# A change to a kernel

A Trainium2 kernel in raw Bass. Each change is traced through the code before it is run; then its result is given, and at the end why.

## The inputs

The reference program's inputs, by name, type and shape:

~~~text
L0_attn_x: float32 [32, 512, 256]
L0_attn_ln1_w: float32 [256]
L0_attn_ln1_b: float32 [256]
L0_attn_ln2_w: float32 [256]
L0_attn_ln2_b: float32 [256]
L0_attn_q_w: float32 [256, 256]
L0_attn_q_b: float32 [256]
L0_attn_k_w: float32 [256, 256]
L0_attn_k_b: float32 [256]
L0_attn_v_w: float32 [256, 256]
L0_attn_v_b: float32 [256]
L0_attn_o_w: float32 [256, 256]
L0_attn_o_b: float32 [256]
L0_attn_in_proj_w: float32 [256, 1024]
L0_attn_conv_w: float32 [512, 4]
L0_attn_conv_b: float32 [512]
L0_attn_x_proj_w: float32 [512, 48]
L0_attn_dt_w: float32 [16, 512]
L0_attn_dt_b: float32 [512]
L0_attn_A_log: float32 [512, 16]
L0_attn_D_param: float32 [512]
L0_attn_ssm_out_w: float32 [512, 256]
L0_attn_mix_weight: float32 [256]
L0_attn_ffn_w1: float32 [256, 1024]
L0_attn_ffn_b1: float32 [1024]
L0_attn_ffn_w2: float32 [1024, 256]
L0_attn_ffn_b2: float32 [256]
L0_ffn_base_w: float32 [256, 256]
L0_ffn_base_b: float32 [256]
L0_ffn_lora_A: float32 [8, 256, 16]
L0_ffn_lora_B: float32 [8, 16, 256]
L0_ffn_router_w: float32 [8, 256]
L0_ffn_router_b: float32 [8]
L0_c: float32 [32, 256]
L0_wmod: float32 [256, 1536]
~~~

## The kernel

This version passes the check below. Parts that the changes do not touch are left out, as marked.

~~~python
from contextlib import ExitStack
import concourse.bass as bass
from concourse import mybir
ALU = mybir.AluOpType
ACT = mybir.ActivationFunctionType
F32 = mybir.dt.float32
BF16 = mybir.dt.bfloat16
AX_X = mybir.AxisListType.X
B, L, D = 32, 512, 256
P = 128
TB = L // P
KT = D // P
H, HD = 16, 16
G = 4
NG = H // G
DI = 2 * D
J = DI // P
N = 16
R = 16
K_CONV = 4
FF = 4 * D
FT = FF // P
E, LR = 8, 16
EPS = 1e-5
LORA_SCALE = 2.0
SOFTPLUS_CAP = 80.0
JP = 2
UNITS = N * J // JP
BANKS = 3
RING = 4
AR = 4
BC_SLOTS = 4
ACT_LEAD = 2
POOL_LEAD = 1
PE_LAG = 2
PE_START = 3
Q_PART = [0, 0, 1, 1, 0, 2]
K_PART = [0, 1, 0, 1, 2, 0]
TERMS = len(Q_PART)
PV_LAG = 2
QK_ROWS = TERMS * HD
MASKED = -1e30
FIN = ["gate", "yt0", "yt1", "yt2", "yt3", "sso0", "sso1", "l2s", "l2a", "h2t0", "h2t1",
       "f1_0", "f1_1", "f1_2", "f1_3", "f1_4", "f1_5", "f1_6", "f1_7", "gelu", "f2_0", "f2_1",
       "x2", "l3a", "h3t0", "h3t1", "route", "route2", "lora", "axt", "out0", "out1", "put"]
Z = ["z0", "z1", "z2", "z3", "zsilu", "v0", "v1"]
ATT = (["ld0", "mx0a", "mx0b", "mx0c", "mt0", "ld1", "mx1a", "mx1b", "mx1c", "mt1"]
       + [f"st0_{k}" for k in range(TB)] + ["on0", "ld2", "mx2a", "mx2b", "mx2c", "mt2"]
       + [f"st1_{k}" for k in range(TB)] + ["on1", "ld3", "mx3a", "mx3b", "mx3c", "mt3"]
       + [f"st2_{k}" for k in range(TB)] + ["on2"]
       + [f"st3_{k}" for k in range(TB)] + ["on3", "ot0", "ot1", "op0", "op1"])
PREP = ["load", "l0s", "l0a", "l1a", "xt0", "xt1", "qk0", "qk1", "qk2", "qk3",
        "xs0", "xs1", "xs2", "xs3", "xsilu", "xp", "dt0", "dt1", "dt2", "dt3", "sp", "u"]
class Signal:
    def __init__(self, sem, per):
        self.sem, self.per = sem, per
class Batch:
    def __init__(self, reg, off):
        self.reg, self.off = reg, off
    @property
    def index(self):
        return self.off if self.reg is None else self.reg * 2 + self.off
    def next(self, n=1):
        return Batch(self.reg, self.off + n)
    def at(self, signal, n=None):
        n = signal.per if n is None else n
        fixed = self.off * signal.per + n
        return fixed if self.reg is None else self.reg * (2 * signal.per) + fixed
    def wait(self, engine, signal, n=None):
        engine.wait_ge(signal.sem, self.at(signal, n))
    def wait_last(self, engine, signal, n=None):
        n = signal.per if n is None else n
        if self.reg is None and self.off == 0:
            return
        engine.wait_ge(signal.sem, self.next(-1).at(signal, n))
class Bank:
    def __init__(self):
        self.last = None
    def fill(self, pe, b, freed_by, n):
        if self.last is not None:
            before, signal, count = self.last
            before.wait(pe, signal, count)
        self.last = b, freed_by, n
    def into_loop(self, reg):
        b, signal, n = self.last
        self.last = Batch(reg, b.off), signal, n
        self.entry = b.off, signal, n
    def out_of_loop(self, turns):
        b, signal, n = self.last
        assert self.entry == (b.off - 2, signal, n)
        self.last = Batch(None, b.off + turns - 2), signal, n
def adaln_block(nc: bass.Bass, d, out):
    ctx = ExitStack()
    with ctx:
        def sb(name, shape, dt=F32):
            return ctx.enter_context(nc.sbuf_tensor(name, shape, dt))
        def pb(name):
            return ctx.enter_context(nc.psum_tensor(name, [P, 512], F32))
        def sem(name):
            return ctx.enter_context(nc.semaphore(name))
        def sig(name, per):
            return Signal(sem(name), per)
        def dram(name, shape, dt=F32):
            return nc.dram_tensor(name, shape, dt).ap()
# ... lines 105 to 125 left out
        A = sb("A", [P, J, N])
# ... lines 127 to 155 left out
        def stats_tiles(name):
            return (sb(name + "_st", [P, TB, 6]), sb(name + "_mv", [P, TB, 2]), sb(name + "_rs", [P, TB]))
        lns = [stats_tiles(f"ln{n}") for n in range(4)]
        REGION = 8704
        region = sb("region", [P, REGION])
        at = [0]
        def view(words, dt=F32):
            v = region[:, at[0]:at[0] + words]
            at[0] += words
            assert at[0] <= REGION
            return v if dt == F32 else v.bitcast(dt)
# ... lines 167 to 170 left out
        probs = view(G * L).rearrange("p (h t) -> p h t", h=G)
# ... lines 172 to 174 left out
        at[0] = 0
# ... lines 176 to 183 left out
        at[0] = 0
# ... lines 185 to 200 left out
        mx = sb("mx", [P, 2, 16])
# ... lines 202 to 210 left out
        pM = [pb(f"pM{m}") for m in range(BANKS)]
# ... lines 212 to 240 left out
        t_ps, p_exp, pv_ok = sig("t_ps", H * TB), sig("p_exp", H * TB), sig("pv_ok", H * TB)
# ... lines 242 to 256 left out
        def last_of_attention(b, eng):
            b.wait(eng, op_ps)
        def drive(eng, unit, step, banks=(), before=None, after=None):
            def turn(b, first, last):
                for k, names in enumerate(SCHEDULE):
                    unit(b, k, first, last)
                    for name in names:
                        if name in FIN_SET:
                            if not first:
                                step(name, b.next(-1))
                        elif name in PREP_SET:
                            if not last:
                                step(name, b.next(1))
                        else:
                            step(name, b)
            for name in PREP:
                step(name, Batch(None, 0))
            if before:
                before(Batch(None, 0))
            turn(Batch(None, 0), True, False)
            with eng.Fori(0, (B - 2) // 2) as i:
                for bank in banks:
                    bank.into_loop(i)
                turn(Batch(i, 1), False, False)
                turn(Batch(i, 2), False, False)
            for bank in banks:
                bank.out_of_loop(B - 2)
            turn(Batch(None, B - 1), False, True)
            if after:
                after(Batch(None, B - 1))
            for name in FIN:
                step(name, Batch(None, B - 1))
        def parity(b):
            return b.off % 2
        @block.sync
        def _(sp):
            n_loads = [0]
            def load(dst, src):
                n_loads[0] += 1
                sp.dma_start(dst, src).then_inc(w_loaded, 16)
# ... lines 297 to 336 left out
            def bc_row(b, n):
                g = n // BC_SLOTS
                slot = n % BC_SLOTS
                if n >= BC_SLOTS:
                    last = (n - BC_SLOTS + 1) * J // JP
                    b.wait(sp, b_ok, last)
                    b.wait(sp, p_ok, last)
                else:
                    row = N - (N - slot - 1) % BC_SLOTS - 1
# ... lines 346 to 350 left out
                sp.dma_start(bc[:, slot], src.partition_broadcast(P)).then_inc(bc_in[slot], 16)
            def unit(b, k, first, last):
                if k == 0:
                    for n in range(BC_SLOTS - 1):
                        bc_row(b, n)
                elif k % (J // JP) == 0:
                    n = k // (J // JP) + BC_SLOTS - 2
                    if n < N:
                        bc_row(b, n)
            def step(name, b):
# ... lines 361 to 377 left out
                elif name[:2] == "ld":
# ... lines 379 to 385 left out
                    for op, tiles, parts in ((0, Qs, Q_PART), (1, Ks, K_PART)):
                        for c, part in enumerate(parts):
                            src = qk_d[b.index, op, part].rearrange("(h r) t -> r h t", r=HD)[:, g * G:(g + 1) * G, :]
                            sp.dma_start(tiles[s][c * HD:(c + 1) * HD], src).then_inc(qks_in[s].sem, 16)
                    sp.dma_start(Ks[s][QK_ROWS:QK_ROWS + 2], ones_d).then_inc(qks_in[s].sem, 16)
                elif name[:2] == "mt":
                    g = int(name[2])
                    b.wait(sp, mr_ok, 2 * g + 2)
                    for part in range(2):
                        dst = Qs[g % 2][QK_ROWS + part:QK_ROWS + part + 1].rearrange("o h (q p) -> o (h q) p", p=P)
                        sp.dma_start(dst, mrow[:, part, :]).then_inc(mrow_in.sem, 16)
                elif name == "ot0":
                    b.wait_last(sp, x2_ok, 1)
# ... lines 399 to 419 left out
        def _(pool):
            count = [0]
            def link(ins):
                count[0] += 1
                ins.then_inc(pool_c, 1)
                pool.wait_ge(pool_c, count[0])
# ... lines 426 to 438 left out
            def rstd(b, n):
                b.wait(pool, mv[n])
                nc.gpsimd.tensor_tensor(lns[n][2][:], lns[n][1][:, :, 1], eps4[:], ALU.add).then_inc(ve[n].sem, 1)
                b.wait(pool, ve[n])
                nc.gpsimd.tensor_tensor(lns[n][2][:], lns[n][2][:], mhalf4[:], ALU.pow).then_inc(rs[n].sem, 1)
            def row(ap):
                return ap.unsqueeze(1).broadcast_to([P, TB, D])
            def unit(b, k, first, last):
                if k < UNITS - POOL_LEAD:
                    fill_state(b, k + POOL_LEAD)
                elif not last:
                    fill_state(b.next(1), k + POOL_LEAD - UNITS)
            def start(b):
                for k in range(POOL_LEAD):
                    fill_state(b, k)
            def fill_state(b, k):
# ... lines 455 to 457 left out
                if jp == 0:
                    slot = n % BC_SLOTS
                    per = len(range(slot, N, BC_SLOTS))
                    b.wait(pool, Signal(bc_in[slot], 16 * per), 16 * (n // BC_SLOTS + 1))
                if k >= RING:
                    b.wait(pool, y_ok, k - RING + 1)
                else:
                    b.wait_last(pool, y_ok, UNITS + k - RING + 1)
                par = parity(b)
                nc.gpsimd.tensor_tensor(state[:, k % RING], us[:, par, jp * JP:(jp + 1) * JP, :],
                                        bc[:, n % BC_SLOTS, 0, :].unsqueeze(1).broadcast_to([P, JP, L]),
                                        ALU.mult).then_inc(b_ok.sem, 1)
            def step(name, b):
                if name == "l0s":
                    rstd(b, 0)
                elif name == "l0a":
                    b.wait(pool, n0)
                    b.wait(pool, moda_in)
                    b.wait_last(pool, xt_ps)
                    nc.gpsimd.tensor_tensor(ht[:], xt[:], row(mod_a[:, 1, :]), ALU.mult).then_inc(h_made.sem, 1)
                    b.wait(pool, h_made, 1)
                    nc.gpsimd.tensor_tensor(ht[:], ht[:], row(mod_a[:, 0, :]), ALU.add).then_inc(h_made.sem, 1)
                    b.wait(pool, h_made, 2)
                    nc.gpsimd.tensor_tensor(xt[:], ht[:], row(ob_row[:]), ALU.add).then_inc(h_made.sem, 1)
                elif name == "l1a":
                    rstd(b, 1)
                elif name == "u":
                    par = parity(b)
                    b.wait(pool, dt_ok)
                    nc.gpsimd.tensor_tensor(us[:, par], dts[:, par], xc[:], ALU.mult).then_inc(u_ok.sem, 1)
                elif name == "l2s":
                    rstd(b, 2)
                elif name == "f1_0":
                    b.wait(pool, n2)
                    nc.gpsimd.tensor_tensor(x1[:], x1[:], row(f2b_row[:]), ALU.add).then_inc(x1b.sem, 1)
                elif name == "x2":
                    b.wait(pool, r_ok)
                    b.wait(pool, modg_in)
                    b.wait(pool, xr_in)
                    nc.gpsimd.tensor_tensor(nrm, x1[:], row(mod_g[:, 0, :]), ALU.mult).then_inc(x2_ok.sem, 1)
                    b.wait(pool, x2_ok, 1)
                    nc.gpsimd.tensor_tensor(xr, xr, nrm, ALU.add).then_inc(x2_ok.sem, 1)
                elif name == "l3a":
                    rstd(b, 3)
                elif name == "put":
                    b.wait(pool, o_sum)
                    nc.gpsimd.tensor_tensor(nrm, nrm, row(mod_g[:, 1, :]), ALU.mult).then_inc(o_gb.sem, 1)
                    b.wait(pool, o_gb)
                    nc.gpsimd.tensor_tensor(nrm, nrm, xr, ALU.add).then_inc(o_fin.sem, 1)
            pool.wait_ge(built, BUILT)
            drive(pool, unit, step, before=start)
        @block.scalar
        def _(act):
            act.wait_ge(w_loaded, 16 * N_LOADS)
            act.activation(alpha, alpha, ACT.Sigmoid).then_inc(act_c, 1)
            act.activation(A[:], A[:], ACT.Exp).then_inc(act_c, 1)
            act.activation(c_raw, c_raw, ACT.Silu).then_inc(act_c, 1)
            act.wait_ge(act_c, 3)
            act.activation(A[:], A[:], ACT.Copy, scale=-1.0).then_inc(act_c, 1)
            act.wait_ge(built, BUILT)
            act.wait_ge(act_c, 4)
            def unit(b, k, first, last):
                if k < UNITS - ACT_LEAD:
                    decays(b, k + ACT_LEAD)
                elif not last:
                    decays(b.next(1), k + ACT_LEAD - UNITS)
            def start(b):
                for k in range(ACT_LEAD):
                    decays(b, k)
            def decays(b, k):
# ... lines 528 to 533 left out
                else:
                    b.wait_last(act, s_ok, UNITS + k - AR + 1)
                for jj in range(JP):
                    j = jp * JP + jj
                    act.activation(decay[:, k % AR, jj, 1:L], dts[:, par, j, 1:L], ACT.Exp,
                                   scale=A[:, j, n:n + 1]).then_inc(a_ok.sem, 1)
            def step(name, b):
                if name[:2] == "xt":
# ... lines 542 to 560 left out
                elif name[0] == "v":
                    n = int(name[1])
                    b.wait(act, v_ps, n + 1)
                    b.wait_last(act, pv_ok)
                    act.activation(vt[:, 2 * n:2 * n + 2, :, 0:HD],
                                   pM[bank_of(name, 0)][:].rearrange("p (t h r) -> p t h r", t=2, h=H),
                                   ACT.Copy).then_inc(v_ok.sem, 1)
                elif name[:3] in ("xs0", "xs1", "xs2", "xs3"):
                    j = int(name[2])
                    b.wait(act, xs_ps, j + 1)
                    b.wait_last(act, d_done)
                    act.activation(xc[:, j], pM[bank_of(name, 0)][:], ACT.Identity, scale=conv_w[:, j, K_CONV - 1:K_CONV],
                                   bias=conv_b[:, j:j + 1]).then_inc(xs_a.sem, 1)
                elif name == "xsilu":
                    b.wait(act, xs_c)
                    act.activation(xc[:], xc[:], ACT.Silu).then_inc(xc_ok.sem, 1)
                elif name == "xp":
                    b.wait(act, xp_ps)
                    b.wait(act, qk_s)
                    act.activation(dbc[:], pM[bank_of(name, 0)][:], ACT.Copy).then_inc(xp_ok.sem, 1)
                elif name[:2] == "dt":
                    j = int(name[2])
                    b.wait(act, dt_ps, j + 1)
                    if not (b.reg is None and b.off < 2):
                        b.next(-2).wait(act, b_ok)
                    act.activation(us[:, parity(b), j], pM[bank_of(name, 0)][:], ACT.Identity, bias=dt_b[:, j:j + 1])\
                       .then_inc(dt_x.sem, 1)
                elif name == "sp":
                    par = parity(b)
                    b.wait(act, dt_m)
                    act.activation(dts[:, par], dts[:, par], ACT.Exp).then_inc(dt_e.sem, 1)
                    b.wait(act, dt_e, 1)
                    act.activation(dts[:, par], dts[:, par], ACT.Ln, bias=1.0).then_inc(dt_e.sem, 1)
                elif name in ("z0", "z1", "z2", "z3"):
                    n = int(name[1])
                    b.wait(act, z_ps, n + 1)
                    b.wait_last(act, yt_ps)
                    act.activation(zs[:, n], pM[bank_of(name, 0)][:], ACT.Copy).then_inc(z_raw.sem, 1)
                elif name == "zsilu":
                    b.wait(act, z_raw)
                    act.activation(zs[:], zs[:], ACT.Silu).then_inc(z_ok.sem, 1)
                elif name[:2] == "st":
                    g, kb = int(name[2]), int(name[4])
                    for h in range(G):
                        e = (g * TB + kb) * G + h
                        n = L - kb * P
                        b.wait(act, t_ps, e + 1)
                        if e >= G:
                            b.wait(act, pv_ok, e - G + 1)
                        else:
                            b.wait_last(act, o_fin)
                        act.activation(probs[:, h, 0:n], pM[bank_of(name, h)][:, 0:n], ACT.Exp, scale=HD ** -0.5)\
                           .then_inc(p_exp.sem, 1)
                elif name[:2] == "on":
                    g = int(name[2])
                    b.wait(act, pv_ok, (g + 1) * G * TB)
                    if g:
                        b.wait(act, ot_ps, g)
                    else:
                        b.wait_last(act, o_fin)
                    act.activation(oT, pO[:], ACT.Copy).then_inc(o_ev.sem, 1)
                elif name[:2] == "ot":
                    k = int(name[2])
                    b.wait(act, at_ps, k + 1)
                    act.activation(aoT[:, k], pM[bank_of(name, 0)][:], ACT.Identity, bias=qkv_b[:, 2, k:k + 1])\
                       .then_inc(at_ok.sem, 1)
                elif name[:2] == "yt":
                    j = int(name[2])
                    b.wait(act, yt_ps, j + 1)
                    b.wait_last(act, so_ps)
                    act.activation(ygT[:, j], pM[bank_of(name, 0)][:], ACT.Copy).then_inc(yt_ok.sem, 1)
                elif name[:3] == "h2t":
                    k = int(name[3])
                    b.wait(act, h2_ps, k + 1)
                    act.activation(h2T[:, k], pM[bank_of(name, 0)][:], ACT.Identity, scale=ln2[:, 0, k:k + 1],
                                   bias=ln2[:, 1, k:k + 1]).then_inc(h2_ok.sem, 1)
                elif name[:3] == "f1_":
                    f = int(name[3])
                    b.wait(act, f1_ps, f + 1)
                    act.activation(gT[:, f], pM[bank_of(name, 0)][:], ACT.Identity, bias=f1_b[:, f:f + 1])\
                       .then_inc(f1_raw.sem, 1)
                elif name == "gelu":
# ... lines 643 to 650 left out
                elif name == "route2":
                    b.wait(act, rt_c)
                    act.activation(ew[:], lg[:], ACT.Exp).then_inc(ex_ok.sem, 1)
                elif name == "axt":
                    b.wait(act, axt_ps)
                    act.activation(axT, pM[bank_of(name, 0)][:], ACT.Copy).then_inc(axt_ok.sem, 1)
            drive(act, unit, step, before=start)
        @block.tensor
        def _(pe):
# ... lines 660 to 663 left out
            def done(ins, read_by):
                n_pe[0] += 1
                ins.then_inc(pe_c, 1)
                pe.wait_ge(dve_c, read_by)
# ... lines 668 to 688 left out
            banks = [Bank() for _ in range(BANKS)]
            def next_bank(name, i, b, freed_by, n):
                banks[bank_of(name, i)].fill(pe, b, freed_by, n)
                return pM[bank_of(name, i)]
            def skip_part(b):
                b.wait(pe, xd_ok)
                b.wait_last(pe, gated)
                for j in range(J):
                    for t in range(TB):
                        ins = pe.matmul(pY[t][:, j * P:(j + 1) * P], xc[:, j, t * P:(t + 1) * P], ident[:],
                                        is_transpose=True, start=(j == 0), stop=False, skip_group_check=True)
                ins.then_inc(d_done.sem, 1)
            def add(b, a):
                b.wait(pe, p_ok, a + 1)
                for jj in range(JP):
                    j = (a % (J // JP)) * JP + jj
                    for t in range(TB):
                        ins = pe.matmul(pY[t][:, j * P:(j + 1) * P], state[:, a % RING, jj, t * P:(t + 1) * P],
                                        ident[:], is_transpose=True, start=False,
                                        stop=(a >= UNITS - J // JP), skip_group_check=True)
                ins.then_inc(y_ok.sem, 1)
            def unit(b, k, first, last):
                if k < PE_LAG:
                    if not first:
                        add(b.next(-1), UNITS - PE_LAG + k)
                elif k == PE_START:
                    skip_part(b)
                    for a in range(PE_START - PE_LAG + 1):
                        add(b, a)
                elif k > PE_START:
                    add(b, k - PE_LAG)
            def finish(b):
                for a in range(UNITS - PE_LAG, UNITS):
                    add(b, a)
            def turned(name, src, sig_, b, freed_by, n):
                ps = next_bank(name, 0, b, freed_by, n)
                for t in range(TB):
                    ins = pe.transpose(ps[:, t * P:(t + 1) * P], src(t), ident[:])
                ins.then_inc(sig_.sem, 1)
            def probs_v(b, e):
                g, kb, h = e // (TB * G), e // G % TB, e % G
                if e % (TB * G) == 0:
                    b.wait(pe, v_ok)
                    if g:
                        b.wait(pe, o_ev, g)
                    else:
                        b.wait_last(pe, o_ev)
                b.wait(pe, p_exp, e + 1)
                pe.matmul(pO[32 * h:32 * h + HD + 1, kb * P:L], vt[:, kb, g * G + h, :],
                          probs[:, h, 0:L - kb * P], start=(kb == 0), stop=(kb == TB - 1),
                          skip_group_check=True).then_inc(pv_ok.sem, 1)
            def step(name, b):
# ... lines 741 to 779 left out
                elif name in ("z0", "z1", "z2", "z3"):
# ... lines 781 to 786 left out
                    ins.then_inc(z_ps.sem, 1)
                elif name[:2] == "mx":
                    g = int(name[2])
                    q, kk = Qs[g % 2], Ks[g % 2]
                    if name[3] == "a":
                        b.wait(pe, qks_in[g % 2], (g // 2 + 1) * (2 * TERMS + 1) * 16)
                    for i, e in enumerate(MAX_PART[name[3]]):
                        qb, heads = MAX_FILLS[e]
                        n = (qb + 1) * P
                        ps = next_bank(name, i, b, mx_ok, 11 * g + e + 1)
                        for s, h in enumerate(heads):
                            pe.matmul(ps[:, s * n:(s + 1) * n], q[0:QK_ROWS, h, qb * P:(qb + 1) * P],
                                      kk[0:QK_ROWS, h, 0:n], start=True, stop=False, skip_group_check=True)
                            ins = pe.matmul(ps[:, (s + 1) * n - P:(s + 1) * n], identb[:], mask_qk[:],
                                            start=False, stop=True, skip_group_check=True)
                        ins.then_inc(s_ps.sem, 1)
                elif name[:2] == "mt":
                    g = int(name[2])
                    b.wait(pe, nm_ok, g + 1)
                    ps = next_bank(name, 0, b, mr_ok, 2 * g + 2)
                    pe.transpose(ps[0:16, 0:P], nmx[:], ident[:]).then_inc(s_ps.sem, 1)
                elif name[:2] == "st":
                    g, kb = int(name[2]), int(name[4])
                    q, kk = Qs[g % 2], Ks[g % 2]
                    if kb == 0:
                        b.wait(pe, mrow_in, 32 * (g + 1))
                    for h in range(G):
                        e = (g * TB + kb) * G + h
                        n = L - kb * P
                        ps = next_bank(name, h, b, p_exp, e + 1)
                        pe.matmul(ps[:, 0:n], kk[0:QK_ROWS + 2, h, kb * P:(kb + 1) * P],
                                  q[0:QK_ROWS + 2, h, kb * P:L], start=True, stop=False, skip_group_check=True)
                        pe.matmul(ps[:, 0:P], mask_qk[:], identb[:], start=False, stop=True,
                                  skip_group_check=True).then_inc(t_ps.sem, 1)
                        if kb * G + h >= PV_LAG:
                            probs_v(b, e - PV_LAG)
                    if kb == TB - 1:
                        for late in range(PV_LAG):
                            probs_v(b, e - PV_LAG + 1 + late)
                elif name[:2] == "on":
                    g = int(name[2])
                    b.wait(pe, o_ev, g + 1)
                    turned(name, lambda t: oT[:, t * P:(t + 1) * P], ot_ps, b, on_ok, g + 1)
                elif name[:2] == "ot":
                    k = int(name[2])
                    b.wait(pe, on_ok)
                    turned(name, lambda t: otok[:, t, k * P:(k + 1) * P], at_ps, b, at_ok, k + 1)
                elif name[:2] == "op":
                    n = int(name[2])
                    b.wait(pe, at_ok)
                    ps = next_bank(name, 0, b, x1p_ok, n + 1)
                    for t in range(2):
                        for k in range(KT):
# ... lines 840 to 846 left out
                elif name[:3] == "sso":
                    n = int(name[3])
                    b.wait(pe, yt_ok)
                    ps = next_bank(name, 0, b, x1_ok, n + 1)
                    for t in range(2):
                        for j in range(J):
# ... lines 853 to 911 left out
        def _(dve):
            count = [0]
            def link(ins):
                count[0] += 1
                ins.then_inc(dve_c, 1)
                dve.wait_ge(dve_c, count[0])
# ... lines 918 to 954 left out
            def stats(b, n, src):
                st, mvt, _ = lns[n]
                for t in range(TB):
                    v.bn_stats(st[:, t, :], src[:, t, :]).then_inc(bn[n].sem, 1)
                b.wait(dve, bn[n])
                v.memset(held[:], 0.0)
                for t in range(TB):
                    v.bn_aggr(mvt[:, t, :], st[:, t, :]).then_inc(mv[n].sem, 1)
            def normalise(b, n, dst, src, sig_):
                _, mvt, rst = lns[n]
                b.wait(dve, rs[n])
                for t in range(TB):
                    v.tensor_scalar(dst[:, t, :], src[:, t, :], mvt[:, t, 0:1], rst[:, t:t + 1],
                                    ALU.subtract, ALU.mult).then_inc(sig_.sem, 1)
            def times_c(b, k):
                n = k // (J // JP)
                b.wait(dve, s_ok, k + 1)
                v.tensor_tensor(state[:, k % RING], state[:, k % RING],
                                bc[:, n % BC_SLOTS, 1, :].unsqueeze(1).broadcast_to([P, JP, L]),
                                ALU.mult).then_inc(p_ok.sem, 1)
            def unit(b, k, first, last):
                b.wait(dve, a_ok, JP * (k + 1))
                b.wait(dve, b_ok, k + 1)
                v.tensor_tensor_scan(state[:, k % RING].rearrange("p j t -> p (j t)"),
                                     decay[:, k % AR].rearrange("p j t -> p (j t)"),
                                     state[:, k % RING].rearrange("p j t -> p (j t)"),
                                     0.0, ALU.mult, ALU.add).then_inc(s_ok.sem, 1)
                if k:
                    times_c(b, k - 1)
                if k == UNITS - 1:
                    times_c(b, k)
            def step(name, b):
                if name == "l0s":
                    b.wait(dve, x_in)
                    stats(b, 0, xt)
                elif name == "l0a":
                    normalise(b, 0, xt, xt, n0)
                elif name == "l1a":
                    b.wait(dve, h_made, 2)
                    stats(b, 1, ht)
                    b.wait(dve, h_made)
                    normalise(b, 1, ht, ht, n1)
                elif name[:2] == "qk":
                    n = int(name[2])
                    b.wait(dve, qk_f, n + 1)
                    if n:
                        b.wait(dve, qk_out, 16 * n)
                    else:
                        b.wait_last(dve, qk_out)
                    v.tensor_copy(qkp[:, 0], qkf[:]).then_inc(qk_s.sem, 1)
# ... lines 1005 to 1009 left out
                    v.tensor_tensor(qkp[:, 2], qkf[:], qkp[:, 1], ALU.subtract).then_inc(qk_s.sem, 1)
                elif name in ("xs0", "xs1", "xs2", "xs3"):
                    j = int(name[2])
                    b.wait(dve, xs_a, j + 1)
                    for s in range(1, K_CONV):
                        if s > 1:
                            b.wait(dve, xs_c, 3 * j + s - 1)
                        v.scalar_tensor_tensor(
                            out=xc[:, j, s:L], in0=pM[bank_of(name, 0)][:, 0:L - s],
                            scalar=conv_w[:, j, K_CONV - 1 - s:K_CONV - s], in1=xc[:, j, s:L],
                            op0=ALU.mult, op1=ALU.add).then_inc(xs_c.sem, 1)
                elif name == "sp":
                    par = parity(b)
                    b.wait(dve, dt_x)
                    v.tensor_scalar(dts[:, par], us[:, par], SOFTPLUS_CAP, None, ALU.min).then_inc(dt_m.sem, 1)
                    b.wait(dve, dt_e)
                    v.tensor_tensor(dts[:, par], dts[:, par], us[:, par], ALU.max).then_inc(dt_ok.sem, 1)
                elif name == "u":
                    b.wait(dve, u_ok)
                    for j in range(J):
                        v.tensor_scalar(xc[:, j], xc[:, j], D_par[:, j:j + 1], None, ALU.mult).then_inc(xd_ok.sem, 1)
                elif name[:2] == "mx":
                    g = int(name[2])
                    if name[3] == "a" and g:
                        b.wait(dve, nm_ok, g)
                    mxv = mx[:, g % 2].rearrange("p (h q) -> p h q", q=TB)
                    for i, e in enumerate(MAX_PART[name[3]]):
                        qb, heads = MAX_FILLS[e]
                        n = (qb + 1) * P
                        b.wait(dve, s_ps, 12 * g + e + 1)
                        v.tensor_reduce(mxv[:, heads[0]:heads[-1] + 1, qb],
                                        pM[bank_of(name, i)][:, 0:len(heads) * n].rearrange("p (h k) -> p h k", k=n),
                                        AX_X, ALU.max).then_inc(mx_ok.sem, 1)
                    if name[3] == "c":
                        b.wait(dve, mx_ok, 11 * (g + 1))
                        if g:
                            b.wait(dve, s_ps, 12 * g)
                        else:
                            b.wait_last(dve, s_ps)
                        v.tensor_scalar(nmx[:], mx[:, g % 2], -1.0, None, ALU.mult).then_inc(nm_ok.sem, 1)
                elif name[:2] == "mt":
                    g = int(name[2])
                    b.wait(dve, s_ps, 12 * g + 12)
                    if g:
                        b.wait(dve, mrow_in, 32 * g)
                    else:
                        b.wait_last(dve, mrow_in)
                    pS = pM[bank_of(name, 0)]
                    v.tensor_copy(mrow[:, 0], pS[0:16, 0:P]).then_inc(mr_ok.sem, 1)
                    b.wait(dve, mr_ok, 2 * g + 1)
                    v.tensor_tensor(mrow[:, 1], pS[0:16, 0:P], mrow[:, 0], ALU.subtract)\
                     .then_inc(mr_ok.sem, 1)
                elif name[:2] == "on":
                    g = int(name[2])
                    ps = pM[bank_of(name, 0)][:].rearrange("p (t h r) -> p t h r", t=TB, r=32)
                    b.wait(dve, ot_ps, g + 1)
                    if g:
                        b.wait(dve, on_ok, g)
                    v.reciprocal(rden[:], ps[:, :, :, HD]).then_inc(rd_ok.sem, 1)
                    b.wait(dve, rd_ok, g + 1)
                    v.tensor_tensor(otok[:, :, g * G * HD:(g + 1) * G * HD].rearrange("p t (h r) -> p t h r", r=HD),
                                    ps[:, :, :, 0:HD], rden[:].unsqueeze(3).broadcast_to([P, TB, G, HD]),
                                    ALU.mult).then_inc(on_ok.sem, 1)
                elif name[:2] == "op":
# ... lines 1074 to 1076 left out
                    v.tensor_tensor(x1[:, 2 * n:2 * n + 2], x1[:, 2 * n:2 * n + 2],
                                    pM[bank_of(name, 0)][:].rearrange("p (t f) -> p t f", t=2), ALU.add)\
                     .then_inc(x1p_ok.sem, 1)
                elif name == "gate":
                    b.wait(dve, y_ok)
                    b.wait(dve, z_ok)
                    for t in range(TB):
                        v.tensor_tensor(zs[:, t], zs[:, t], pY[t][:], ALU.mult).then_inc(gated.sem, 1)
                elif name[:3] == "sso":
# ... lines 1086 to 1088 left out
                    v.tensor_tensor(x1[:, 2 * n:2 * n + 2], x1[:, 2 * n:2 * n + 2],
                                    pM[bank_of(name, 0)][:].rearrange("p (t f) -> p t f", t=2), ALU.add)\
                     .then_inc(x1_ok.sem, 1)
                elif name == "l2s":
                    b.wait(dve, x1_ok)
                    stats(b, 2, x1)
                elif name == "l2a":
                    last_of_attention(b, dve)
                    b.wait_last(dve, out_done)
                    normalise(b, 2, nrm, x1, n2)
                elif name[:3] == "f2_":
                    n = int(name[3])
                    b.wait(dve, f2_ps, n + 1)
                    b.wait(dve, x1b)
                    v.tensor_tensor(x1[:, 2 * n:2 * n + 2], x1[:, 2 * n:2 * n + 2],
                                    pM[bank_of(name, 0)][:].rearrange("p (t f) -> p t f", t=2), ALU.add)\
                     .then_inc(r_ok.sem, 1)
                elif name == "l3a":
                    b.wait(dve, x2_ok)
                    stats(b, 3, xr)
                    normalise(b, 3, nrm, xr, n3)
                elif name == "route":
                    b.wait(dve, rt_ps)
                    v.tensor_tensor(lg[:], pM[bank_of(name, 0)][:, 0:TB * E].rearrange("p (t e) -> p t e", e=E),
                                    rb_row[:].unsqueeze(1).broadcast_to([P, TB, E]), ALU.add)\
                     .then_inc(rt_c.sem, 1)
                    b.wait(dve, rt_c, 1)
                    v.memset(held[:], 0.0)
                    for t in range(TB):
                        v.max(top[:, t, :], lg[:, t, :]).then_inc(rt_c.sem, 1)
                    b.wait(dve, rt_c, 5)
                    v.tensor_tensor(keep[:], lg[:], top[:, :, 1:2].broadcast_to([P, TB, E]), ALU.is_ge)\
                     .then_inc(rt_c.sem, 1)
                    b.wait(dve, rt_c, 6)
                    v.tensor_tensor(lg[:], lg[:], top[:, :, 0:1].broadcast_to([P, TB, E]), ALU.subtract)\
                     .then_inc(rt_c.sem, 1)
                elif name == "route2":
                    b.wait(dve, ex_ok)
                    v.tensor_tensor(ew[:], ew[:], keep[:], ALU.mult).then_inc(ew_ok.sem, 1)
                    b.wait(dve, ew_ok, 1)
                    v.tensor_reduce(esum[:], ew[:], AX_X, ALU.add).then_inc(ew_ok.sem, 1)
                    b.wait(dve, ew_ok, 2)
                    v.reciprocal(esum[:], esum[:]).then_inc(ew_ok.sem, 1)
                    b.wait(dve, ew_ok, 3)
                    v.scalar_tensor_tensor(out=ew[:], in0=ew[:], scalar=LORA_SCALE,
                                           in1=esum[:].unsqueeze(2).broadcast_to([P, TB, E]),
                                           op0=ALU.mult, op1=ALU.mult).then_inc(ew_ok.sem, 1)
                elif name == "lora":
                    b.wait(dve, la_ps)
                    b.wait(dve, ew_ok)
                    v.tensor_tensor(ax.rearrange("p t (e r) -> p t e r", e=E),
                                    pM[bank_of(name, 0)][:].rearrange("p (t e r) -> p t e r", t=TB, e=E),
                                    ew[:].unsqueeze(3).broadcast_to([P, TB, E, LR]), ALU.mult)\
                     .then_inc(ax_ok.sem, 1)
                elif name in ("out0", "out1"):
                    n = int(name[3])
                    b.wait(dve, out_ps, n + 1)
                    v.tensor_tensor(nrm[:, 2 * n:2 * n + 2], pM[bank_of(name, 0)][:].rearrange("p (t f) -> p t f", t=2),
                                    bb_row[:].unsqueeze(1).broadcast_to([P, 2, D]), ALU.add)\
                     .then_inc(o_sum.sem, 1)
            drive(dve, unit, step)
MAX_FILLS = ([(3, [h]) for h in range(G)] + [(2, [h]) for h in range(G)]
             + [(1, [0, 1]), (1, [2, 3]), (0, [0, 1, 2, 3])])
MAX_PART = {"a": range(0, 4), "b": range(4, 8), "c": range(8, 11)}
N_LOADS = 35
CLEARED = 4
BUILT = 11
MODS_READY = 16
MODS_DONE = MODS_READY + 1
DVE_SETUP = MODS_DONE + 7
FIN_SET, PREP_SET = set(FIN), set(PREP)
def make_schedule():
    slots = [[] for _ in range(UNITS)]
    def spread(names, first, last):
        for n, name in enumerate(names):
            slots[first + n * (last - first) // len(names)].append(name)
    spread(FIN, 1, 18)
    spread(Z, 4, 9)
    spread(PREP, 5, 32)
    spread(ATT, 16, 32)
    return slots
SCHEDULE = make_schedule()
def place_products():
    place, n = {}, 0
    for names in SCHEDULE:
        for name in names:
            if name[:2] == "mx":
                products = len(MAX_PART[name[3]])
            elif name[:2] == "st":
                products = G
            else:
                products = 0 if name in NO_PRODUCT else 1
            for i in range(products):
                place[name, i] = n % BANKS
                n += 1
    return place
NO_PRODUCT = {"gate", "l2s", "l2a", "gelu", "x2", "l3a", "route2", "put", "zsilu", "load", "l0s", "l0a", "l1a",
              "xsilu", "sp", "u", "ld0", "ld1", "ld2", "ld3"}
PLACE = place_products()
def bank_of(name, i):
    return PLACE[name, i]
_INS = ["x", "ln1_w", "ln1_b", "ln2_w", "ln2_b", "q_w", "q_b", "k_w", "k_b", "v_w", "v_b", "o_w", "o_b",
        "in_proj_w", "conv_w", "conv_b", "x_proj_w", "dt_w", "dt_b", "A_log", "D_param", "ssm_out_w",
        "mix_weight", "ffn_w1", "ffn_b1", "ffn_w2", "ffn_b2"]
_INS = {**{n: "L0_attn_" + n for n in _INS},
        **{n: "L0_ffn_" + n for n in ("base_w", "base_b", "lora_A", "lora_B", "router_w", "router_b")},
        "c": "L0_c", "wmod": "L0_wmod"}
def kernel(**inputs):
# ... lines 1197 to 1202 left out
    for name, full in _INS.items():
        a = _np.ascontiguousarray(inputs[full])
        arrays[f"in_{name}_dram"] = a
        args[name] = nc.dram_tensor(f"in_{name}_dram", a.shape, _mybir.dt.from_np(a.dtype), kind="ExternalInput").ap()
    out = nc.dram_tensor("out_dram", (B, L, D), _mybir.dt.float32, kind="ExternalOutput").ap()
    adaln_block(nc, args, out)
    r = _run(nc, [arrays], core_ids=[0])
    return r.results[0]["out_dram"]
~~~

## The check

Each version is built for the chip and then run in the instruction-level simulator with its race detector on. The run must end, and the outputs must be finite and agree with the reference within bounds. A version can fail by a data race, a semaphore race, a deadlock, NaN or inf, wrong values, a read of memory that it has not written, or a refusal by the build. The simulator fills memory that was never written with NaN and refuses most reads of bytes that still belong to an earlier tile.

## Change 1, to the kernel above

~~~diff
--- before.py
+++ after.py
@@ -42,15 +42,15 @@
 MASKED = -1e30
 FIN = ["gate", "yt0", "yt1", "yt2", "yt3", "sso0", "sso1", "l2s", "l2a", "h2t0", "h2t1",
        "f1_0", "f1_1", "f1_2", "f1_3", "f1_4", "f1_5", "f1_6", "f1_7", "gelu", "f2_0", "f2_1",
-       "x2", "l3a", "h3t0", "h3t1", "route", "route2", "lora", "axt", "out0", "out1", "put"]
+       "x2", "l3s", "l3a", "h3t0", "h3t1", "route", "route2", "lora", "axt", "out0", "out1", "put"]
 Z = ["z0", "z1", "z2", "z3", "zsilu", "v0", "v1"]
-ATT = (["ld0", "mx0a", "mx0b", "mx0c", "mt0", "ld1", "mx1a", "mx1b", "mx1c", "mt1"]
-       + [f"st0_{k}" for k in range(TB)] + ["on0", "ld2", "mx2a", "mx2b", "mx2c", "mt2"]
-       + [f"st1_{k}" for k in range(TB)] + ["on1", "ld3", "mx3a", "mx3b", "mx3c", "mt3"]
-       + [f"st2_{k}" for k in range(TB)] + ["on2"]
-       + [f"st3_{k}" for k in range(TB)] + ["on3", "ot0", "ot1", "op0", "op1"])
-PREP = ["load", "l0s", "l0a", "l1a", "xt0", "xt1", "qk0", "qk1", "qk2", "qk3",
-        "xs0", "xs1", "xs2", "xs3", "xsilu", "xp", "dt0", "dt1", "dt2", "dt3", "sp", "u"]
+MAXIMA = [f"{name}{part}" for g in range(NG)
+          for name, parts in ((f"ld{g}", [""]), (f"mx{g}", "abcdef"), (f"mt{g}", [""])) for part in parts]
+ATT = ([f"{name}{part}" for g in range(NG)
+        for name, parts in ([(f"st{g}_{kb}", "ab") for kb in range(TB)] + [(f"oe{g}", [""]), (f"on{g}", [""])])
+        for part in parts] + ["ot0", "ot1", "op0", "op1"])
+PREP = ["load", "l0s", "l0a", "l1s", "l1a", "xt0", "xt1", "qk0", "qk1", "qk2", "qk3",
+        "xs0", "xs1", "xs2", "xs3", "xsilu", "xp", "dt0", "dt1", "dt2", "dt3", "sp1", "sp2", "sp3", "u", "ud"]
 class Signal:
     def __init__(self, sem, per):
         self.sem, self.per = sem, per
@@ -479,7 +479,7 @@
                     nc.gpsimd.tensor_tensor(ht[:], ht[:], row(mod_a[:, 0, :]), ALU.add).then_inc(h_made.sem, 1)
                     b.wait(pool, h_made, 2)
                     nc.gpsimd.tensor_tensor(xt[:], ht[:], row(ob_row[:]), ALU.add).then_inc(h_made.sem, 1)
-                elif name == "l1a":
+                elif name == "l1s":
                     rstd(b, 1)
                 elif name == "u":
                     par = parity(b)
@@ -497,7 +497,7 @@
                     nc.gpsimd.tensor_tensor(nrm, x1[:], row(mod_g[:, 0, :]), ALU.mult).then_inc(x2_ok.sem, 1)
                     b.wait(pool, x2_ok, 1)
                     nc.gpsimd.tensor_tensor(xr, xr, nrm, ALU.add).then_inc(x2_ok.sem, 1)
-                elif name == "l3a":
+                elif name == "l3s":
                     rstd(b, 3)
                 elif name == "put":
                     b.wait(pool, o_sum)
@@ -585,7 +585,7 @@
                         b.next(-2).wait(act, b_ok)
                     act.activation(us[:, parity(b), j], pM[bank_of(name, 0)][:], ACT.Identity, bias=dt_b[:, j:j + 1])\
                        .then_inc(dt_x.sem, 1)
-                elif name == "sp":
+                elif name == "sp2":
                     par = parity(b)
                     b.wait(act, dt_m)
                     act.activation(dts[:, par], dts[:, par], ACT.Exp).then_inc(dt_e.sem, 1)
@@ -601,7 +601,7 @@
                     act.activation(zs[:], zs[:], ACT.Silu).then_inc(z_ok.sem, 1)
                 elif name[:2] == "st":
                     g, kb = int(name[2]), int(name[4])
-                    for h in range(G):
+                    for h in HALF[name[5]]:
                         e = (g * TB + kb) * G + h
                         n = L - kb * P
                         b.wait(act, t_ps, e + 1)
@@ -609,9 +609,9 @@
                             b.wait(act, pv_ok, e - G + 1)
                         else:
                             b.wait_last(act, o_fin)
-                        act.activation(probs[:, h, 0:n], pM[bank_of(name, h)][:, 0:n], ACT.Exp, scale=HD ** -0.5)\
+                        act.activation(probs[:, h, 0:n], pM[bank_of(name, h % 2)][:, 0:n], ACT.Exp, scale=HD ** -0.5)\
                            .then_inc(p_exp.sem, 1)
-                elif name[:2] == "on":
+                elif name[:2] == "oe":
                     g = int(name[2])
                     b.wait(act, pv_ok, (g + 1) * G * TB)
                     if g:
@@ -810,17 +810,17 @@
                     q, kk = Qs[g % 2], Ks[g % 2]
                     if kb == 0:
                         b.wait(pe, mrow_in, 32 * (g + 1))
-                    for h in range(G):
+                    for h in HALF[name[5]]:
                         e = (g * TB + kb) * G + h
                         n = L - kb * P
-                        ps = next_bank(name, h, b, p_exp, e + 1)
+                        ps = next_bank(name, h % 2, b, p_exp, e + 1)
                         pe.matmul(ps[:, 0:n], kk[0:QK_ROWS + 2, h, kb * P:(kb + 1) * P],
                                   q[0:QK_ROWS + 2, h, kb * P:L], start=True, stop=False, skip_group_check=True)
                         pe.matmul(ps[:, 0:P], mask_qk[:], identb[:], start=False, stop=True,
                                   skip_group_check=True).then_inc(t_ps.sem, 1)
                         if kb * G + h >= PV_LAG:
                             probs_v(b, e - PV_LAG)
-                    if kb == TB - 1:
+                    if kb == TB - 1 and name[5] == "b":
                         for late in range(PV_LAG):
                             probs_v(b, e - PV_LAG + 1 + late)
                 elif name[:2] == "on":
@@ -989,9 +989,10 @@
                     stats(b, 0, xt)
                 elif name == "l0a":
                     normalise(b, 0, xt, xt, n0)
-                elif name == "l1a":
+                elif name == "l1s":
                     b.wait(dve, h_made, 2)
                     stats(b, 1, ht)
+                elif name == "l1a":
                     b.wait(dve, h_made)
                     normalise(b, 1, ht, ht, n1)
                 elif name[:2] == "qk":
@@ -1018,13 +1019,15 @@
                             out=xc[:, j, s:L], in0=pM[bank_of(name, 0)][:, 0:L - s],
                             scalar=conv_w[:, j, K_CONV - 1 - s:K_CONV - s], in1=xc[:, j, s:L],
                             op0=ALU.mult, op1=ALU.add).then_inc(xs_c.sem, 1)
-                elif name == "sp":
+                elif name == "sp1":
                     par = parity(b)
                     b.wait(dve, dt_x)
                     v.tensor_scalar(dts[:, par], us[:, par], SOFTPLUS_CAP, None, ALU.min).then_inc(dt_m.sem, 1)
+                elif name == "sp3":
+                    par = parity(b)
                     b.wait(dve, dt_e)
                     v.tensor_tensor(dts[:, par], dts[:, par], us[:, par], ALU.max).then_inc(dt_ok.sem, 1)
-                elif name == "u":
+                elif name == "ud":
                     b.wait(dve, u_ok)
                     for j in range(J):
                         v.tensor_scalar(xc[:, j], xc[:, j], D_par[:, j:j + 1], None, ALU.mult).then_inc(xd_ok.sem, 1)
@@ -1040,7 +1043,7 @@
                         v.tensor_reduce(mxv[:, heads[0]:heads[-1] + 1, qb],
                                         pM[bank_of(name, i)][:, 0:len(heads) * n].rearrange("p (h k) -> p h k", k=n),
                                         AX_X, ALU.max).then_inc(mx_ok.sem, 1)
-                    if name[3] == "c":
+                    if name[3] == "f":
                         b.wait(dve, mx_ok, 11 * (g + 1))
                         if g:
                             b.wait(dve, s_ps, 12 * g)
@@ -1103,9 +1106,10 @@
                     v.tensor_tensor(x1[:, 2 * n:2 * n + 2], x1[:, 2 * n:2 * n + 2],
                                     pM[bank_of(name, 0)][:].rearrange("p (t f) -> p t f", t=2), ALU.add)\
                      .then_inc(r_ok.sem, 1)
-                elif name == "l3a":
+                elif name == "l3s":
                     b.wait(dve, x2_ok)
                     stats(b, 3, xr)
+                elif name == "l3a":
                     normalise(b, 3, nrm, xr, n3)
                 elif name == "route":
                     b.wait(dve, rt_ps)
@@ -1122,7 +1126,7 @@
                     b.wait(dve, rt_c, 6)
                     v.tensor_tensor(lg[:], lg[:], top[:, :, 0:1].broadcast_to([P, TB, E]), ALU.subtract)\
                      .then_inc(rt_c.sem, 1)
-                elif name == "route2":
+                elif name == "lora":
                     b.wait(dve, ex_ok)
                     v.tensor_tensor(ew[:], ew[:], keep[:], ALU.mult).then_inc(ew_ok.sem, 1)
                     b.wait(dve, ew_ok, 1)
@@ -1133,7 +1137,6 @@
                     v.scalar_tensor_tensor(out=ew[:], in0=ew[:], scalar=LORA_SCALE,
                                            in1=esum[:].unsqueeze(2).broadcast_to([P, TB, E]),
                                            op0=ALU.mult, op1=ALU.mult).then_inc(ew_ok.sem, 1)
-                elif name == "lora":
                     b.wait(dve, la_ps)
                     b.wait(dve, ew_ok)
                     v.tensor_tensor(ax.rearrange("p t (e r) -> p t e r", e=E),
@@ -1149,7 +1152,7 @@
             drive(dve, unit, step)
 MAX_FILLS = ([(3, [h]) for h in range(G)] + [(2, [h]) for h in range(G)]
              + [(1, [0, 1]), (1, [2, 3]), (0, [0, 1, 2, 3])])
-MAX_PART = {"a": range(0, 4), "b": range(4, 8), "c": range(8, 11)}
+MAX_PART = {part: range(2 * i, min(2 * i + 2, 11)) for i, part in enumerate("abcdef")}
 N_LOADS = 35
 CLEARED = 4
 BUILT = 11
@@ -1158,15 +1161,20 @@
 DVE_SETUP = MODS_DONE + 7
 FIN_SET, PREP_SET = set(FIN), set(PREP)
 def make_schedule():
-    slots = [[] for _ in range(UNITS)]
+    at = []
     def spread(names, first, last):
         for n, name in enumerate(names):
-            slots[first + n * (last - first) // len(names)].append(name)
-    spread(FIN, 1, 18)
+            at.append((first + (n + 0.5) * (last - first) / len(names), name))
+    spread(FIN, 1, 16)
     spread(Z, 4, 9)
     spread(PREP, 5, 32)
-    spread(ATT, 16, 32)
-    return slots
+    for g, first in enumerate((16, 18, 21.5, 25)):
+        spread(MAXIMA[g * 8:g * 8 + 8], first, first + (2, 3, 3.5, 4)[g])
+    for g, first in enumerate((18, 21.2, 25.2, 29)):
+        spread(ATT[g * 10:g * 10 + 10], first, first + (3.2, 3.5, 3.5, 2.2)[g])
+    spread(ATT[40:], 31.3, 32)
+    at.sort()
+    return [[name for when, name in at if int(when) == k] for k in range(UNITS)]
 SCHEDULE = make_schedule()
 def place_products():
     place, n = {}, 0
@@ -1175,15 +1183,16 @@
             if name[:2] == "mx":
                 products = len(MAX_PART[name[3]])
             elif name[:2] == "st":
-                products = G
+                products = len(HALF[name[5]])
             else:
                 products = 0 if name in NO_PRODUCT else 1
             for i in range(products):
                 place[name, i] = n % BANKS
                 n += 1
     return place
-NO_PRODUCT = {"gate", "l2s", "l2a", "gelu", "x2", "l3a", "route2", "put", "zsilu", "load", "l0s", "l0a", "l1a",
-              "xsilu", "sp", "u", "ld0", "ld1", "ld2", "ld3"}
+HALF = {"a": (0, 1), "b": (2, 3)}
+NO_PRODUCT = {"gate", "l2s", "l2a", "gelu", "x2", "l3s", "l3a", "route2", "put", "zsilu", "load", "l0s", "l0a",
+              "l1s", "l1a", "xsilu", "sp1", "sp2", "sp3", "u", "ud", "oe0", "oe1", "oe2", "oe3", "ld0", "ld1", "ld2", "ld3"}
 PLACE = place_products()
 def bank_of(name, i):
     return PLACE[name, i]
~~~

### Trace

1. Hunks in order.
- Name lists: FIN gains "l3s"; ATT splits into MAXIMA (ld, mx a..f, mt) and ATT (st halves, oe, on, ot, op); PREP gains l1s, sp1..sp3, ud.
- Pool: rstd(1) and rstd(3) move to "l1s" and "l3s".
- ACT: "sp" becomes "sp2"; "st" runs two heads per step with `bank_of(name, h % 2)`; the oT copy moves from "on" to "oe".
- PE: st runs in halves, and the late probs_v only in half b.
- DVE: l1, l3 and sp are split; `xc*D` is under "ud"; nm follows part "f"; the route2 arithmetic is under "lora".
- Tables: MAX_PART has six parts; make_schedule sorts by fractional time; HALF is added and NO_PRODUCT is extended.

2. Do the lists cut correctly? One MAXIMA group is ld, six mx and mt, 8 names, matching `MAXIMA[g * 8:g * 8 + 8]`. One ATT group is 8 halves plus oe and on, 10 names, and `ATT[40:]` is ot0, ot1, op0, op1. "st0_3b" has name[4]="3" and name[5]="b". MAX_PART gives 0-1, 2-3, 4-5, 6-7, 8-9, 10, which covers 11 fills once. The largest time is op1, 31.3+3.5*0.7/4=31.91, so int gives 31 and no name is lost. HALF, MAX_PART and NO_PRODUCT are all assigned before `PLACE = place_products()`.

3. Attention times. ld0 16.13, mt0 17.88; st0 18.16 to 20.56, oe0 20.72, on0 21.04. ld1 18.19, mt1 20.81; st1 21.38 to 23.83, on1 24.53. ld2 21.72, mt2 24.78; st2 25.38 to 27.83, on2 28.53. ld3 25.25, mt3 28.75; st3 29.11 to 30.65, oe3 30.87, on3 31.09; ot0 31.39. Each mt g precedes st g. Each ld g+2 follows on g, as before; whatever ld waits for stands in its left-out lines. The new interleaving is st g beside mx g+1, which use opposite g%2 halves of Qs and Ks.

4. Can st0 and mx1 disturb each other's counters? mx and mt count s_ps and mx_ok; st counts t_ps and p_exp. Within each family the order of e is unchanged: `12 * g + e + 1`, `11 * g + e + 1`, `(g * TB + kb) * G + h`. DVE part f waits `mx_ok, 11 * (g + 1)` and then `s_ps, 12 * g`, the transpose of g-1, before rewriting nmx. mrow is guarded by `mrow_in, 32 * g`. Separate families leave nothing shared.

5. Banks in halves. PE fills `next_bank(name, h % 2, b, p_exp, e + 1)`; ACT reads `bank_of(name, h % 2)`; two products are placed per half, h=2 and 3 mapping to 0 and 1. A multi-product name gets distinct banks, since products are consecutive modulo 3. Every refill calls `before.wait(pe, signal, count)`, so PE against ACT or DVE on one bank is ordered even where turns omit FIN or PREP. No collision follows.

6. Loop assertion `self.entry == (b.off - 2, signal, n)`. The last three products of any turn are ot1, op0, op1 (ud has none), on three distinct banks. After turn 0 each holds off 0, and after the loop body off 2 with the same signal and count. It holds.

7. Deadlock in probabilities? ACT at e waits `pv_ok, e - G + 1`, the product e-4. PE issues it right after scores e-2, before scores e. PE's probs_v(e-2) waits p_exp e-1, whose scores are already issued. First trip: half a gives e=0,1 with no probs_v; half b gives e=2 then probs_v 0, e=3 then probs_v 1. Middle: e=4 then 2. Last of g: e=15 then 13, then late 14 and 15. The condition `name[5] == "b"` keeps the late pair single; without it half a would repeat. An mx fill following half a waits at most for p_exp of that half, needing pv at most e-4, already issued.

8. oe before on. ACT oe waits all pv of g and `ot_ps, g`, from PE's on g-1, earlier. PE's on waits `o_ev, g + 1`, earlier in the order. The first probs_v of g+1 waits `o_ev, g`. oT and pO are both protected.

9. The recurrence leads run before slot steps. PREP step is 27/26=1.038: sp1 27.33, sp2 28.37, sp3 29.40, u 30.44, ud 31.48. Pool's unit 31 runs fill_state(b+1, 0), reading us; u is in slot 30, before it on Pool. Question: is u complete, since Pool order does not bind the Q7 cores? The Trainium skill (GPSIMD Engine Reference) says core k serves its own 16 partitions in every instruction, and warns of stale reads of partitions another core wrote. us is written and read on the same partitions, and u's slot is 30 as before; whether the fill waits for `u_ok` stands in left-out lines (455 to 457). ACT decays(b+1, 0) is at slot 30, after sp3's slot 29; its dt wait is left out (lines 528 to 533), and the relative order of sp2 and decays on ACT is as before, sp formerly in slot 29. dts ready cannot be judged further from printed lines.

10. Does splitting sp create a cycle? DVE sp1 waits dt_x (ACT dt3, 26.29); ACT sp2 waits dt_m; DVE sp3 waits dt_e; Pool u waits dt_ok; DVE ud waits u_ok. Each wait points to an earlier name. DVE scans between them need b_ok k+1 and a_ok from the preceding slots, and Pool's fill needs y_ok from PE's add k-3, one slot earlier. Pool's unit 31 needs SP's slot 0 of b+1, but no Pool step sits in slot 31, and SP's printed ot0 waits only for last batch's x2_ok. It runs through.

11. l1 and l3. Pool's l1s waits mv from DVE's l1s, which waits `h_made, 2`. DVE's l1a then waits all of h_made, covering the read of ht by Pool's third instruction, before overwriting. `b.wait(dve, rs[n])` covers the scalars, since Pool waited mv first. l3 has the same shape on xr.

12. route2 into lora. ACT route2 writes ew after rt_c's seventh; DVE's lora waits ex_ok, chains ew_ok 1..4, then la_ps. PE's lora product needs no ew in the printed lines (its own lines are left out), and axt comes later. keep was written before rt_c 7.

13. FIN against the rest. 34 names over 15 slots: gate 1.22 (PE's last add in slot 1 precedes, unit before steps), yt3 2.99 before z0 4.36, put 15.78 before ld0 16.13. The region tiles shared with attention are less overlapped than before. skip_part in slot 3 waits gated, from slot 1. v1 8.64 precedes xt0 10.71. xs0 16.94 waits d_done from slot 3.

14. Prologue and epilogue iterate PREP and FIN themselves, which contain their own new names in dependency order. Prefix matches catch no new name wrongly in the printed branches.

15. Weighing: apart from Pool's unit 31, which needs SP's slot 0 of b+1 (step 10), no printed wait points forward in the new order, and counts are unchanged. The riskiest new access is the st scores interleaved with mx in three banks, closed by `before.wait(pe, signal, count)`; next is Pool's first fill reading us, with u ahead of it in slot 30 as before and any wait for `u_ok` in left-out lines. Left-out ld, decays and PE branches keep a small risk. The forecast is a pass.

Verdict before the run: it passes the check (chance of passing: 86 in 100).

### Result

The version passed the check.

## Why change 1 passed

A near version deadlocked:

~~~text
DeadlockException: Deadlock detected!
simulate(): machine quiescent with 8 timeline(s) still parked — deadlock:
  Core 0: SP waits for PL, PL waits for DVE, DVE waits for PE, PE waits for SP.
  The program has branches, so an instruction said to be still to come may never run.
  Core 0: SP is stuck at I-12181 (FusedRegOps, just before kernel.py:389): o_fin (Sem216) is 0 and must be >= 1. PL I-1516 (TensorTensor, kernel.py:506) would add 1, but comes 1 instruction after I-1514, where PL is stuck; 3 more instructions would add to it.
[cut]
~~~

From that version to this one:

~~~diff
--- before.py
+++ after.py
@@ -1162,14 +1162,18 @@
 FIN_SET, PREP_SET = set(FIN), set(PREP)
 def make_schedule():
-    slots = [[] for _ in range(UNITS)]
+    at = []
     def spread(names, first, last):
         for n, name in enumerate(names):
-            slots[first + n * (last - first) // len(names)].append(name)
-    spread(FIN, 1, 18)
+            at.append((first + (n + 0.5) * (last - first) / len(names), name))
+    spread(FIN, 1, 16)
     spread(Z, 4, 9)
     spread(PREP, 5, 32)
-    spread(MAXIMA, 16, 28)
-    spread(ATT, 20, 32)
-    return slots
+    for g, first in enumerate((16, 18, 21.5, 25)):
+        spread(MAXIMA[g * 8:g * 8 + 8], first, first + (2, 3, 3.5, 4)[g])
+    for g, first in enumerate((18, 21.2, 25.2, 29)):
+        spread(ATT[g * 10:g * 10 + 10], first, first + (3.2, 3.5, 3.5, 2.2)[g])
+    spread(ATT[40:], 31.3, 32)
+    at.sort()
+    return [[name for when, name in at if int(when) == k] for k in range(UNITS)]
 SCHEDULE = make_schedule()
 def place_products():
~~~

The tightest place is the tail of batch b-1 against the head of attention in batch b. SP's "ld0" reaches an `o_fin` wait. Its line is not printed; the message puts it just before the load DMA. Only Pool's "put" meets it, after `b.wait(pool, o_sum)`, and the last `o_sum` add needs PE's "out1". PE's "mx0a" waits `qks_in`, which SP's "ld0" fills. "out1" must therefore precede "mx0a" on PE.

The near version used `spread(FIN, 1, 18)` with 34 names: "out1", index 32, falls in slot 1+32*17//34 = 17. `spread(MAXIMA, 16, 28)` puts "ld0" and "mx0a" in slot 16. That gives the message's ring: SP waits for PL, PL for DVE, DVE for PE, PE for SP, with `o_fin` 0 in the first turn that runs FIN steps. The waits of PL, DVE and PE are likely `o_sum`, `s_ps` and `qks_in`; the message does not name them.

The original kernel had 33 FIN names, so "out1" sat in slot 1+31*17//33 = 16, and FIN names stood ahead of ATT names there. Adding "l3s" removed that.

Here `spread(FIN, 1, 16)` gives "out1" 15.34 and "put" 15.78, before "ld0" 16.13 and "mx0a" 16.38. The rule comes from the code; the ring from the message.

On a chip. No chip run of this version is shown, and a pass in the simulator leaves that open.

The trace in hindsight. The forecast was right. Step 13 decides it, with "put 15.78 before ld0 16.13", but it treats this as region overlap and never follows "out1", `o_sum`, `o_fin`, "ld0", `qks_in`, "mx0a". Step 15 instead ranks the bank interleaving first.

Step 3 is false in one number: "st0 18.16 to 20.56"; the last half has index 7, so 18+7.5*0.32 = 20.40. The order is unaffected. Step 8 gives the wait of the first probs_v of group g+1 as `o_ev, g`; the code's count is the group's own index, so for that group it is g+1, which is what protects pO. The conclusion stands.

Step 3 on what "ld" waits for, step 9 on the dt wait in `decays`, and step 12 on PE's "lora" rested on left-out lines. In the simulator the result settles those doubts and the prefix and loop-assertion checks of steps 14 and 6.

To carry over. When names are added to or respread in a fixed per-engine schedule, recompute the slots where one batch's tail meets the next batch's head, and check that every product the tail's last signal needs is issued before the first step that waits, through another engine, on that signal.
